# A change to a kernel

A Trainium2 kernel in Tile for eight cores. Each change is traced through the code before it is run; then its result is given, and at the end why.

## The inputs

From the reference program:

~~~python
kernel_name = 'mk_adj_ffn_d1_adj_r2_484092'
~~~

The reference program's inputs, by name, type and shape, before any split over the cores:

~~~text
x: bfloat16 [2048, 256]
adj: bfloat16 [2048, 2048]
L0_gnn_W1: bfloat16 [256, 256]
L0_gnn_b1: bfloat16 [256]
L0_gnn_W3: bfloat16 [256, 256]
L0_gnn_b3: bfloat16 [256]
L0_gnn_Wf: bfloat16 [256, 256]
L0_gnn_bf: bfloat16 [256]
L0_ffn_gate_w: bfloat16 [256, 8]
L0_ffn_W1: bfloat16 [8, 256, 1024]
L0_ffn_W2: bfloat16 [8, 1024, 256]
L0_ffn_W3: bfloat16 [8, 256, 1024]
~~~

## The kernel

This version passes the check below.

~~~python
from contextlib import ExitStack
from concourse import mybir
import concourse.bass as bass
from concourse import dve_ops
from concourse.libnrt import PhysicalAddress, get_dma_mask_from_physical, logical_to_physical_core_id
from concourse.masks import make_identity
BF = mybir.dt.bfloat16
I32 = mybir.dt.int32
FP = mybir.dt.float16
F32 = mybir.dt.float32
U32 = mybir.dt.uint32
AF = mybir.ActivationFunctionType
OP = mybir.AluOpType
ET = mybir.EngineType
GROUPS = [list(range(8))]
def input_shard_spec():
    return {"adj": (("core_a", "core_b", "hbm"), None), "x": (("core_a", "core_b", "hbm"), None),
            "L0_ffn_W1": (None, None, "hbm"), "L0_ffn_W3": (None, None, "hbm"), "L0_ffn_W2": (None, "hbm", None)}
def after(tc, late, early, why):
    tc.add_manual_dep(late.ins, early.ins.name, mybir.DependencyInfo(mybir.DependencyClass.Sync, mybir.DependencyReason.DATA), reason=why)
def core(arm, rank):
    return logical_to_physical_core_id(arm.logical - arm.logical % 8 + rank, arm.node_id_4, trn_type="TRN2")
def lanes(src, dst):
    return get_dma_mask_from_physical(src, dst)
def kernel(tc, ins, outs):
    nc = tc.nc
    pid = nc.sync.partition_id()
    with tc.sbuf_pool(name="const", bufs=1) as cp, tc.sbuf_pool(name="work", bufs=1) as wp:
        adjs = [cp.tile([128, 2, 512], BF, name=f"adj{c}") for c in range(4)]
        av = ins["adj"].rearrange("(a p) (c j) -> c p a j", p=128, c=4)
        w1 = cp.tile([128, 2, 256], BF, name="w1")
        w3 = cp.tile([128, 2, 256], BF, name="w3")
        wf = cp.tile([128, 2, 256], BF, name="wf")
        xo = cp.tile([128, 2, 256], BF, name="xo")
        bias = cp.tile([128, 3, 2], BF, name="bias")
        bfr = cp.tile([1, 256], BF, name="bfr")
        gw = cp.tile([128, 2, 8], BF, name="gw")
        W1 = [cp.tile([128, 2, 512], BF, name=f"fw1_{e}") for e in range(8)]
        W3 = [cp.tile([128, 2, 512], BF, name=f"fw3_{e}") for e in range(8)]
        W2 = [cp.tile([128, 4, 256], BF, name=f"fw2_{e}") for e in range(8)]
        def load_weights(lo, hi, behind):
            for w in range(lo, hi):
                e = w // 3
                t, nm = ((W1[e], "L0_ffn_W1"), (W3[e], "L0_ffn_W3"), (W2[e], "L0_ffn_W2"))[w % 3]
                after(tc, nc.sync.dma_start(out=t[:], in_=ins[nm][e].rearrange("(k p) h -> p k h", p=128)), behind, "weights behind the exchange")
        ident = cp.tile([128, 128], BF, name="ident")
        eps = cp.tile([128, 1], F32, name="eps")
        nhalf = cp.tile([128, 1], F32, name="nhalf")
        onesr = cp.tile([1, 128], BF, name="onesr")
        avg = cp.tile([128, 128], BF, name="avg")
        dum = cp.tile([128, 512], BF, name="dum")
        scr = cp.tile([1, 8], F32, name="scr")
        kc = cp.tile([1, 4], I32, name="kc")
        scrp = cp.tile([1, 8], F32, name="scrp")
        biasf = cp.tile([128, 3, 2], F32, name="biasf")
        gwc = cp.tile([128, 2, 8], F32, name="gwc")
        adjT = [cp.tile([128, 4, 256], BF, name=f"adjT{c}") for c in range(4)]
        gwb = cp.tile([128, 2, 2, 8], BF, name="gwb")
        x1 = cp.tile([128, 2, 256], F32, name="x1")
        xn2 = cp.tile([128, 2, 256], FP, name="xn2")
        io4 = cp.tile([128, 2, 2, 8], F32, name="io4")
        ioS = cp.tile([128, 512], FP, name="ioS")
        oh = [cp.tile([128, 512], BF, name=f"oh{i}") for i in range(2)]
        pw = [cp.tile([128, 768], FP, name=f"pw{i}") for i in range(2)]
        pwl = [cp.tile([128, 256], FP, name=f"pwl{i}") for i in range(2)]
        pwt = [cp.tile([128, 512], FP, name=f"pwt{i}") for i in range(2)]
        idf = cp.tile([128, 128], FP, name="idf")
        xs = [cp.tile([128, 2, 768], BF, name=f"xs{s}") for s in range(2)]
        ct = [cp.tile([128, 16], I32, name=f"ct{s}") for s in range(2)]
        xr = [[cp.tile([128, 2, 256], BF, name=f"xr{s}_{e}") for e in range(8)] for s in range(2)]
        ys = [cp.tile([128, 2, 768], BF, name=f"ys{s}") for s in range(2)]
        yq = cp.tile([128, 2, 512], BF, name="yq")
        yT = cp.tile([128, 4, 256], BF, name="yT")
        pwT = cp.tile([128, 4, 256], FP, name="pwT")
        ohs = [cp.tile([128, 512], BF, name=f"ohs{i}") for i in range(2)]
        pw7 = cp.tile([128, 2, 256], FP, name="pw7")
        y7 = cp.tile([128, 2, 256], BF, name="y7")
        h15 = cp.tile([128, 4, 256], BF, name="h15")
        yo = [cp.tile([128, 2, 256], BF, name=f"yo{e}") for e in range(7)]
        tri = cp.tile([128, 128], BF, name="tri")
        ones = cp.tile([128, 128], BF, name="ones")
        oa = [cp.tile([128, 8, 256], BF, name=f"oa{i}") for i in range(2)]
        ob = [cp.tile([128, 256], BF, name=f"ob{i}") for i in range(2)]
        ua = [cp.tile([128, 8, 256], FP, name=f"ua{s}") for s in range(2)]
        ga = [cp.tile([128, 8, 256], FP, name=f"ga{s}") for s in range(2)]
        u = [wp.tile([128, 256], FP, name=f"u{s}") for s in range(2)]
        g = [wp.tile([128, 256], FP, name=f"g{s}") for s in range(2)]
        def swap(stack, dst, src, stream):
            cc = stack.enter_context(tc.collective(replica_groups=GROUPS, shared_outs=dst, sems=1, stream=stream))
            def send():
                for arm in tc.SwitchCoreId([ET.Pool], n=512):
                    to = core(arm, (arm.logical % 8) ^ 1)
                    pa = PhysicalAddress.from_phys(to)
                    mask = lanes(arm.pa.phys, to)
                    for d, s in zip(dst, src):
                        cc.remote_dma(d, s, remote_sem=cc.sems[0], pid=pa.pnc, routing_id=pa.rid, dma_engine_mask=mask)
                    cc.wait_inc(cc.sems[0], len(dst) * bin(lanes(to, arm.pa.phys)).count("1"), acquire=list(dst))
            return send
        order = {ET.PE, ET.Activation, ET.DVE, ET.SP, ET.Pool}
        yr = [cp.tile([128, 2, 256], BF, name=f"yr{b}") for b in range(4)]
        with tc.psum_pool(name="ps", bufs=2) as ps, tc.manual_schedule(engines=order):
            nc.sync.dma_start(out=xo[:], in_=ins["x"].rearrange("(k p) d -> p k d", p=128))
            nc.sync.dma_start(out=w1[:], in_=ins["L0_gnn_W1"].rearrange("(k p) h -> p k h", p=128))
            for c in range(4):
                nc.sync.dma_start(out=adjs[c][:], in_=av[c])
            nc.vector.memset(scr[:], 0.0)
            nc.vector.memset(dum[:], 0.0)
            nc.scalar.activation(scr[:], scr[:], AF.Sqrt)
            nc.vector.memset(eps[:], 1e-5)
            nc.vector.memset(nhalf[:], -0.5)
            nc.vector.memset(onesr[:], 1.0)
            nc.vector.memset(ones[:], 1.0)
            nc.vector.memset(avg[:], 1.0 / 256)
            make_identity(nc, ident[:])
            it = dict(allow_small_or_imprecise_dtypes=True)
            nc.gpsimd.iota(io4[:], [[0, 2], [0, 2], [1, 8]], base=0, channel_multiplier=0, **it)
            nc.gpsimd.iota(ioS[:], [[1, 512]], base=0, channel_multiplier=0, **it)
            for j, v in enumerate((1, 2, 256, 264)):
                nc.gpsimd.memset(kc[:, j:j + 1], v)
            nc.gpsimd.affine_select(out=tri[:], in_=ones[:], pattern=[[1, 128]], compare_op=OP.is_gt, fill=0.0, base=0, channel_multiplier=-1)
            def load_small(behind):
                small = [nc.sync.dma_start(out=w3[:], in_=ins["L0_gnn_W3"].rearrange("(k p) h -> p k h", p=128))]
                for i, nm in enumerate(("L0_gnn_b1", "L0_gnn_b3", "L0_gnn_bf")):
                    small.append(nc.sync.dma_start(out=bias[:, i, :], in_=ins[nm].rearrange("(k p) -> p k", p=128)))
                small.append(nc.sync.dma_start(out=gw[:], in_=ins["L0_ffn_gate_w"].rearrange("(k p) e -> p k e", p=128)))
                small.append(nc.sync.dma_start(out=bfr[:], in_=ins["L0_gnn_bf"].rearrange("(o n) -> o n", o=1)))
                small.append(nc.sync.dma_start(out=wf[:], in_=ins["L0_gnn_Wf"].rearrange("(k p) h -> p k h", p=128)))
                for d in small:
                    after(tc, d, behind, "small weights behind u")
            def warm(n, w=512):
                for _ in range(n):
                    wm = ps.tile([128, 512], F32, name="wm", tag="B", bufs=3)
                    nc.tensor.matmul(wm[:, 0:w], dum[:, 0:128], dum[:, 0:w], start=True, stop=True)
            def warmf(n):
                for _ in range(n):
                    wm = ps.tile([128, 512], F32, name="wf", tag="A", bufs=3)
                    nc.tensor.matmul(wm[:], dum[:, 0:128], dum[:], start=True, stop=True)
            def adj_tr(c):
                tp = ps.tile([128, 4, 256], BF, name="tp", tag="B" if c == 3 else "A", bufs=3)
                for k in range(4):
                    for a in range(2):
                        nc.tensor.transpose(tp[:, k, a * 128:(a + 1) * 128], adjs[c][:, a, k * 128:(k + 1) * 128], ident[:])
                (nc.vector.tensor_copy if c % 2 else nc.scalar.copy)(adjT[c][:], tp[:])
            def spread(dst, src, stream):
                with tc.collective(replica_groups=GROUPS, shared_outs=[dst[0][:], dst[1][:]], sems=2) as cc:
                    for i in range(2):
                        cc.remote_dma_broadcast_einops(dst[i][:], src[i][:], remote_sem=cc.sems[i], repeat="R p f -> S p R f")
                    for i in range(2):
                        cc.wait_inc(cc.sems[i], 16, acquire=[dst[i][:]])
                        nc.gpsimd.memset(scrp[:], 0.0)
            def adj_mm(src, done):
                a = [[ps.tile([128, 128], F32, name=f"a{m}{i}", tag="A" if i else "C", bufs=3 if i else 2) for i in range(2)] for m in range(2)]
                first = None
                for s in range(2):
                    for i in range(2):
                        for m in range(2):
                            for r in range(8):
                                kt = 2 * r + s
                                mm = nc.tensor.matmul(a[m][i][:], src[s][:, r, m * 128:(m + 1) * 128], adjT[kt // 4][:, kt % 4, i * 128:(i + 1) * 128], start=(s == 0 and r == 0), stop=(s == 1 and r == 7))
                                first = first or mm
                            if s:
                                done(m, i, a[m][i])
                return first
            def relu(h, b):
                def done(m, i, a):
                    if m:
                        nc.scalar.activation(h[:, m, i * 128:(i + 1) * 128], a[:], AF.Relu, bias=biasf[:, b, m:m + 1])
                    else:
                        nc.vector.tensor_scalar(out=h[:, m, i * 128:(i + 1) * 128], in0=a[:], scalar1=biasf[:, b, m:m + 1], scalar2=0.0, op0=OP.add, op1=OP.max)
                return done
            warm(4)
            st = wp.tile([128, 2, 6], F32, name="st")
            mv = wp.tile([128, 2, 2], F32, name="mv")
            sd = wp.tile([128, 2], F32, name="sd")
            nb = wp.tile([128, 2], F32, name="nb")
            rs = wp.tile([128, 2], F32, name="rs")
            xT = wp.tile([128, 2, 2, 128], BF, name="xT")
            for i in range(2):
                tpc = ps.tile([128, 2, 128], BF, name="tpc", tag="A", bufs=3)
                for k in range(2):
                    nc.tensor.transpose(tpc[:, k, :], xo[:, i, k * 128:(k + 1) * 128], ident[:])
                nc.scalar.copy(xT[:, i, :, :], tpc[:])
                nc.vector.bn_stats(st[:, i, :], xo[:, i, :])
                nc.vector.bn_aggr(mv[:, i, :], st[:, i, :])
                nc.scalar.activation(sd[:, i:i + 1], mv[:, i, 1:2], AF.Sqrt, bias=eps[:])
            csb = ps.tile([128, 256], F32, name="csb", tag="B", bufs=3)
            for k in range(2):
                nc.tensor.matmul(csb[:], ones[:], w1[:, k, :], start=(k == 0), stop=(k == 1))
            for i in range(2):
                nc.vector.reciprocal(rs[:, i:i + 1], sd[:, i:i + 1])
                nc.vector.scalar_tensor_tensor(out=nb[:, i:i + 1], in0=mv[:, i, 0:1], scalar=-1.0, in1=rs[:, i:i + 1], op0=OP.mult, op1=OP.mult)
            ur = wp.tile([128, 2, 256], F32, name="ur")
            for i in range(2):
                up = ps.tile([128, 256], F32, name="up", tag="B", bufs=3)
                for k in range(2):
                    nc.tensor.matmul(up[:], xT[:, i, k, :], w1[:, k, :], start=(k == 0), stop=(k == 1))
                nc.scalar.activation(ur[:, i, :], up[:], AF.Copy, scale=rs[:, i:i + 1])
                ul = nc.vector.scalar_tensor_tensor(out=u[i][:], in0=csb[:], scalar=nb[:, i:i + 1], in1=ur[:, i, :], op0=OP.mult, op1=OP.add)
            load_small(ul)
            spread(ua, u, "u")
            for b in range(2):
                nc.gpsimd.memset(oa[b][:], 0.0)
                nc.gpsimd.memset(xs[b][:, :, 512:768], 0.0)
            for b in range(4):
                nc.gpsimd.memset(yr[b][:], 0.0)
            for c in range(4):
                adj_tr(c)
            nc.vector.tensor_copy(biasf[:], bias[:])
            h1T = wp.tile([128, 2, 256], FP, name="h1T")
            relu1 = relu(h1T, 0)
            def gpart(i):
                gp = ps.tile([128, 256], F32, name="gp", tag="B", bufs=3)
                for k in range(2):
                    nc.tensor.matmul(gp[:], h1T[:, k, i * 128:(i + 1) * 128], w3[:, k, :], start=(k == 0), stop=(k == 1))
                nc.scalar.copy(g[i][:], gp[:])
            def done1(m, i, a):
                relu1(m, i, a)
                if i and not m:
                    gpart(0)
            f1 = adj_mm(ua, done1)
            load_weights(0, 2, f1)
            gm = ps.tile([128, 8], F32, name="gm", tag="B", bufs=3)
            for k in range(2):
                nc.tensor.matmul(gm[:], avg[:], gw[:, k, :], start=(k == 0), stop=(k == 1))
            warmf(1)
            gpart(1)
            for k in range(2):
                nc.vector.tensor_sub(gwc[:, k, :], gw[:, k, :], gm[:])
            spread(ga, g, "g")
            zp = [ps.tile([128, 256], F32, name=f"zp{i}", tag="B", bufs=3) for i in range(2)]
            for i in range(2):
                nc.tensor.matmul(zp[i][:], onesr[:], bfr[:], start=True, stop=False)
            warmf(4)
            nc.vector.tensor_copy(gwb[:, :, 0, :], gwc[:])
            nc.vector.tensor_sub(gwb[:, :, 1, :], gwc[:], gwb[:, :, 0, :])
            nc.scalar.activation(scr[:], scr[:], AF.Silu)
            lp = ps.tile([128, 2, 8], F32, name="lp", tag="B", bufs=3)
            for i in range(2):
                for k in range(2):
                    for j in range(2):
                        nc.tensor.matmul(lp[:, i, :], xT[:, i, k, :], gwb[:, k, j, :], start=(i == 0 and k == 0 and j == 0), stop=False)
            nc.gpsimd.memset(h15[:], 0.0)
            nc.vector.memset(ys[0][:], 0.0)
            nc.vector.tensor_copy(idf[:], ident[:])
            for i in range(2):
                nc.vector.memset(pw[i][:, 512:768], 0.0)
            for e in range(7):
                nc.vector.memset(yo[e][:], 0.0)
            ENG = {"pe": nc.tensor, "act": nc.scalar, "dve": nc.vector}
            num = {n: [[eng.alloc_register(f"n_{n}_{s}_{e}") for e in range(8)] for s in range(2)] for n, eng in ENG.items()}
            why = "prefix sums of counts that add up to 512"
            off = {}
            shp = [[nc.tensor.shape_register(8 * s + e) for e in range(8)] for s in range(2)]
            sha, shv = ([[(eng.shape_register(16 * s + 2 * e), eng.shape_register(16 * s + 2 * e + 1)) for e in range(8)] for s in range(2)] for eng in (nc.scalar, nc.vector))
            kr = {}
            for n, eng in ENG.items():
                kr[n] = [eng.alloc_register(f"k_{n}_{j}") for j in range(4)]
                eng.load(kr[n], kc[0:1, :])
            h2T = wp.tile([128, 2, 256], FP, name="h2T")
            f2 = adj_mm(ga, relu(h2T, 1))
            load_weights(2, 14, f2)
            ttT = wp.tile([128, 2, 256], FP, name="ttT")
            tt = wp.tile([128, 2, 256], F32, name="tt")
            zt = [ps.tile([128, 2, 128], F32, name=f"zt{i}", tag="C", bufs=2) for i in range(2)]
            for i in range(2):
                for m in range(2):
                    for k in range(2):
                        nc.tensor.matmul(zt[i][:, m, :], wf[:, k, m * 128:(m + 1) * 128], h2T[:, k, i * 128:(i + 1) * 128], start=(k == 0), stop=(k == 1))
                for m in range(2):
                    nc.scalar.activation(ttT[:, m, i * 128:(i + 1) * 128], zt[i][:, m, :], AF.Tanh, bias=biasf[:, 2, m:m + 1])
                for k in range(2):
                    nc.tensor.matmul(zp[i][:], h2T[:, k, i * 128:(i + 1) * 128], wf[:, k, :], start=False, stop=(k == 1))
                nc.scalar.activation(tt[:, i, :], zp[i][:], AF.Tanh)
            for i in range(2):
                for k in range(2):
                    for j in range(2):
                        nc.tensor.matmul(lp[:, i, :], ttT[:, k, i * 128:(i + 1) * 128], gwb[:, k, j, :], start=False, stop=(i == 1 and k == 1 and j == 1))
            warmf(4)
            mx = wp.tile([128, 2, 8], F32, name="mx")
            ix = wp.tile([128, 2, 8], U32, name="ix")
            sq2 = wp.tile([128, 2], F32, name="sq2")
            nm2 = wp.tile([128, 2], F32, name="nm2")
            x1c = wp.tile([128, 2, 256], F32, name="x1c")
            ve2 = wp.tile([128, 2], F32, name="ve2")
            rsd = wp.tile([128, 2], F32, name="rsd")
            junk = wp.tile([128, 256], F32, name="junk")
            nc.vector.tensor_add(x1[:, 0, :], tt[:, 0, :], xo[:, 0, :])
            nc.gpsimd.tensor_add(x1[:, 1, :], tt[:, 1, :], xo[:, 1, :])
            for i in range(2):
                nc.vector.max(mx[:, i, :], lp[:, i, :])
            for i in range(2):
                nc.vector.max_index(ix[:, i, :], mx[:, i, :], lp[:, i, :])
            cmp = wp.tile([128, 2, 2, 16], BF, name="cmp")
            ixb = ix[:, :, 0:2].unsqueeze(3).broadcast_to([128, 2, 2, 8])
            nc.vector.tensor_tensor(out=cmp[:, :, :, 0:8], in0=io4[:], in1=ixb, op=OP.is_equal)
            nc.vector.tensor_tensor(out=cmp[:, :, :, 8:16], in0=io4[:], in1=ixb, op=OP.is_gt)
            sel = wp.tile([128, 2, 16], BF, name="sel")
            nc.vector.tensor_add(sel[:], cmp[:, :, 0, :], cmp[:, :, 1, :])
            for i in range(2):
                nc.scalar.activation(junk[:], x1[:, i, :], AF.Identity, scale=-1.0 / 256, accum_out=nm2[:, i:i + 1])
                nc.scalar.activation(junk[:], x1[:, i, :], AF.Square, bias=nm2[:, i:i + 1], accum_out=sq2[:, i:i + 1])
                nc.scalar.activation(x1c[:, i, :], x1[:, i, :], AF.Identity, bias=nm2[:, i:i + 1])
            for i in range(2):
                nc.gpsimd.tensor_scalar(out=ve2[:, i:i + 1], in0=sq2[:, i:i + 1], scalar1=1.0 / 256, scalar2=1e-5, op0=OP.mult, op1=OP.add)
                nc.gpsimd.tensor_tensor(out=rsd[:, i:i + 1], in0=ve2[:, i:i + 1], in1=nhalf[:], op=OP.pow)
                nc.scalar.activation(xn2[:, i, :], x1c[:, i, :], AF.Copy, scale=rsd[:, i:i + 1])
            ltb = sel[:, :, 8:16]
            rkp = ps.tile([128, 2, 8], F32, name="rkp", tag="B", bufs=3)
            for i in range(2):
                if i:
                    nc.tensor.matmul(rkp[:, 1, :], ones[:], sel[:, 0, 0:8], start=True, stop=False)
                nc.tensor.matmul(rkp[:, i, :], tri[:], sel[:, i, 0:8], start=(i == 0), stop=False)
                nc.tensor.matmul(rkp[:, i, :], ones[:], ltb[:, 0, :], start=False, stop=False)
                nc.tensor.matmul(rkp[:, i, :], ones[:], ltb[:, 1, :], start=False, stop=True)
            cbp = ps.tile([128, 16], F32, name="cbp", tag="B", bufs=3)
            for i in range(2):
                nc.tensor.matmul(cbp[:], ones[:], sel[:, i, :], start=(i == 0), stop=(i == 1))
            warmf(3)
            t4 = wp.tile([128, 2, 2, 8], F32, name="t4")
            nc.vector.tensor_tensor(out=t4[:], in0=cmp[:, :, :, 0:8], in1=rkp[:].unsqueeze(2).broadcast_to([128, 2, 2, 8]), op=OP.mult)
            slot = wp.tile([128, 2, 2], F32, name="slot")
            nc.vector.reduce_sum(out=slot[:], in_=t4[:], axis=mybir.AxisListType.X)
            df = wp.tile([128, 2], F32, name="df")
            nc.vector.tensor_sub(df[:], mx[:, :, 0], mx[:, :, 1])
            for i in range(2):
                nc.vector.tensor_scalar(out=oh[i][:], in0=ioS[:], scalar1=slot[:, i, 0:1], scalar2=None, op0=OP.is_equal)
            for i in range(2):
                nc.vector.scalar_tensor_tensor(out=ohs[i][:], in0=ioS[:], scalar=slot[:, i, 1:2], in1=oh[i][:], op0=OP.is_equal, op1=OP.add)
                if i == 0:
                    nc.vector.tensor_mul(df[:], df[:], rsd[:])
            nc.vector.tensor_scalar(out=ct[0][:, 0:8], in0=cbp[:, 0:8], scalar1=1.0, scalar2=None, op0=OP.max)
            nc.vector.tensor_copy(ct[0][:, 8:16], cbp[:, 8:16])
            th = wp.tile([128, 2], F32, name="th")
            w1s = wp.tile([128, 2], F32, name="w1s")
            nc.scalar.activation(th[:], df[:], AF.Tanh, scale=0.5)
            def counts(s, names=("pe", "act", "dve")):
                for n in names:
                    eng = ENG[n]
                    r = num[n][s]
                    one, two, wa, wb = kr[n]
                    eng.load(r, ct[s][0:1, 0:8])
                    if n == "pe":
                        for q in range(2):
                            eng.move_shape(shp[s][4 * q:4 * q + 4], [[(one, v), (one, one), (one, one), (one, one)] for v in r[4 * q:4 * q + 4]])
                    else:
                        sh = sha if n == "act" else shv
                        for q in range(4):
                            eng.move_shape([*sh[s][2 * q], *sh[s][2 * q + 1]], [[(one, v), (w, two), (one, one), (one, one)] for v in r[2 * q:2 * q + 2] for w in (wa, wb)])
                    if n == "dve":
                        off["dve", s] = offsets(s, ET.DVE)
            def offsets(s, et):
                return nc.values_load_multi_w_load_instructions(ct[s][0:1, 8:16], engines=[et], min_val=0, max_val=512, skip_runtime_bounds_check_because=why)[1]
            nc.vector.tensor_scalar(out=w1s[:], in0=th[:], scalar1=-0.5, scalar2=0.5, op0=OP.mult, op1=OP.add)
            xp = [ps.tile([128, 512], F32, name=f"xp{k}", tag="C", bufs=2) for k in range(2)]
            for i in range(2):
                for k in range(2):
                    nc.tensor.matmul(xp[k][:], xn2[:, i, k * 128:(k + 1) * 128], ohs[i][:], start=(i == 0), stop=(i == 1))
            counts(0, ("pe",))
            for q in range(2):
                nc.scalar.copy(xs[0][:, 0, q * 256:(q + 1) * 256], xp[0][:, q * 256:(q + 1) * 256])
                lastx = nc.vector.tensor_copy(xs[0][:, 1, q * 256:(q + 1) * 256], xp[1][:, q * 256:(q + 1) * 256])
            load_weights(14, 24, lastx)
            for i in range(2):
                nc.scalar.activation(pwt[i][:], ohs[i][:], AF.Copy, scale=w1s[:, i:i + 1])
            counts(0, ("act", "dve"))
            def dyn(t, s):
                return t.shape_from_register(s)
            def region(b):
                s, e = blocks[b]
                if e:
                    n, eng = ("dve", nc.vector) if b < 3 else ("pool", nc.gpsimd)
                    eng.tensor_copy(xr[s][e][:], xs[s][:, :, bass.ds(off[n, s][e], 256)])
            hT = {}
            def pq(b, js=(0, 1)):
                s, e = blocks[b]
                rhs = xr[s][e][:] if e else xs[s][:, :, 0:256]
                if b not in hT:
                    hT[b] = wp.tile([128, 4, 256], BF, name="hT", tag="hT", bufs=4) if b < 15 else h15
                sa, sv = sha[s][e], shv[s][e]
                for j in js:
                    pp = ps.tile([128, 2, 256], F32, name="pp", tag="A", bufs=3)
                    qq = ps.tile([128, 2, 256], F32, name="qq", tag="B", bufs=3)
                    for t, W in ((pp, W1), (qq, W3)):
                        for a in range(2):
                            h = 2 * j + a
                            for k in range(2):
                                nc.tensor.matmul(dyn(t[:, a, :], shp[s][e]), W[e][:, k, h * 128:(h + 1) * 128], dyn(rhs[:, k, :], shp[s][e]), start=(k == 0), stop=(k == 1))
                    sl = wp.tile([128, 2, 264], F32, name="sl", tag="sl", bufs=4)
                    nc.scalar.activation(dyn(sl[:, :, 0:256], sa[1]), dyn(pp[:], sa[0]), AF.Silu)
                    nc.vector.custom_op(dve_ops.TENSOR_MUL_SAT, out=dyn(hT[b][:, 2 * j:2 * j + 2, :], sv[0]), in0=dyn(qq[:], sv[0]), in1=dyn(sl[:, :, 0:256], sv[1]), s0=3.0e38, s1=-3.0e38)
            def down(b):
                s, e = blocks[b]
                yp = ps.tile([128, 2, 256], F32, name="yp", tag="C", bufs=2)
                for k in range(2):
                    for h in range(4):
                        nc.tensor.matmul(dyn(yp[:, k, :], shp[s][e]), W2[e][:, h, k * 128:(k + 1) * 128], dyn(hT[b][:, h, :], shp[s][e]), start=(h == 0), stop=(h == 3))
                nc.scalar.activation(dyn(landing(b)[:], sha[s][e][0]), dyn(yp[:], sha[s][e][0]), AF.Copy)
            def landing(b):
                s, e = blocks[b]
                return yr[b % 4] if s else yo[e]
            def pack(b):
                s, e = blocks[b]
                nc.vector.tensor_copy(ys[s][:, :, bass.ds(off["dve", s][e], 256)], landing(b)[:])
            def turn(y, yt, first):
                for q in range(2):
                    for s in range(2):
                        for k in range(2):
                            c = 2 * q + s
                            nc.tensor.matmul(yt[q][:, s, k * 128:(k + 1) * 128], y[:, k, c * 128:(c + 1) * 128], ident[:], start=(first and s == 0 and k == 0), stop=(not first and s == 1 and k == 1))
            blocks = [(0, e) for e in range(3)] + [(1, e) for e in range(8)] + [(0, e) for e in range(3, 8)]
            def mix2(i, q):
                nc.vector.scalar_tensor_tensor(out=pw[i][:, 256 * q:256 * q + 256], in0=oh[i][:, 256 * q:256 * q + 256], scalar=th[:, i:i + 1], in1=pwt[i][:, 256 * q:256 * q + 256], op0=OP.mult, op1=OP.add)
            def weigh(dst, src, evac):
                tw = ps.tile([128, 2, 256], FP, name="tw", tag="C", bufs=2)
                for s in range(2):
                    for i in range(2):
                        nc.tensor.transpose(tw[:, s, i * 128:(i + 1) * 128], src[i][:, s * 128:(s + 1) * 128], idf[:])
                evac(dst, tw[:])
            def weigh_half(q):
                weigh(pwT[:, 2 * q:2 * q + 2, :], [t[:, 256 * q:256 * q + 256] for t in pw], nc.vector.tensor_copy)
            def regions(lo, hi):
                for b in range(lo, hi):
                    region(b)
            def cut_last():
                for i in range(2):
                    nc.vector.tensor_copy(pwl[i][:], pw[i][:, bass.ds(off["dve", 0][7], 256)])
            beside = {0: [(mix2, 0, 0), (mix2, 1, 0)], 2: [(mix2, 0, 1), (mix2, 1, 1), (weigh_half, 0)], 5: [(weigh_half, 1)], 6: [(cut_last,)], 7: [(weigh, pw7[:], pwl, nc.vector.tensor_copy), (regions, 11, 16)]}
            with ExitStack() as stack:
                send = swap(stack, [ct[1][:], xs[1][:, 0, 0:512], xs[1][:, 1, 0:512]], [ct[0][:], xs[0][:, 0, 0:512], xs[0][:, 1, 0:512]], "x")
                region(1)
                send()
            warmf(2)
            off["pool", 1] = offsets(1, ET.Pool)
            off["pool", 0] = offsets(0, ET.Pool)
            def block(b):
                if b == 3:
                    counts(1)
                pq(b)
                if b == 0:
                    region(2)
                if b >= 2:
                    down(b - 2)
                if 3 <= b < 14:
                    pack(b - 3)
                for f, *a in beside.get(b, ()):
                    f(*a)
            regions(3, 11)
            for b in range(11):
                block(b)
            with ExitStack() as stack:
                send = swap(stack, [yq[:, 0, :], yq[:, 1, :]], [ys[1][:, 0, 0:512], ys[1][:, 1, 0:512]], "y")
                block(11)
                block(12)
                pack(10)
                send()
            pq(13)
            down(11)
            pack(11)
            pq(14)
            down(12)
            pack(12)
            pq(15, (0,))
            down(13)
            pack(13)
            down(14)
            pack(14)
            pq(15, (1,))
            yt = [ps.tile([128, 2, 256], F32, name="yt", tag=tag, bufs=3) for tag in ("A", "B")]
            turn(yq, yt, True)
            turn(ys[0], yt, False)
            yd = [ps.tile([128, 256], F32, name=f"yd{t}", tag="C", bufs=2) for t in range(2)]
            for t in range(2):
                for h in range(4):
                    nc.tensor.matmul(yd[t][:], h15[:, h, t * 128:(t + 1) * 128], W2[7][:, h, :], start=(h == 0), stop=(h == 3))
            nc.scalar.copy(yT[:, 0:2, :], yt[0][:])
            nc.vector.tensor_copy(yT[:, 2:4, :], yt[1][:])
            nc.scalar.copy(y7[:, 0, :], yd[0][:])
            nc.vector.tensor_copy(y7[:, 1, :], yd[1][:])
            op = [ps.tile([128, 256], F32, name=f"op{i}", tag="A", bufs=3) for i in range(2)]
            for i in range(2):
                for s in range(4):
                    nc.tensor.matmul(op[i][:], pwT[:, s, i * 128:(i + 1) * 128], yT[:, s, :], start=(s == 0), stop=False)
                for t in range(2):
                    nc.tensor.matmul(op[i][:], pw7[:, t, i * 128:(i + 1) * 128], y7[:, t, :], start=False, stop=(t == 1))
                nc.vector.tensor_add(ob[i][:], op[i][:], x1[:, i, :])
        parts = ((0, 0, 32), (0, 32, 64), (0, 64, 128), (1, 0, 64), (1, 64, 128))
        with tc.collective(replica_groups=GROUPS, shared_outs=[oa[0][:], oa[1][:]], sems=5, stream="last") as cc:
            for arm in tc.SwitchCoreId([ET.Pool], n=512):
                r = arm.logical % 8
                if r:
                    to = core(arm, 0)
                    pa = PhysicalAddress.from_phys(to)
                    for j, (i, lo, hi) in enumerate(parts):
                        cc.remote_dma(oa[i][lo:hi, r, :], ob[i][lo:hi, :], remote_sem=cc.sems[j], pid=pa.pnc, routing_id=pa.rid, dma_engine_mask=lanes(arm.pa.phys, to))
                else:
                    tot = sum(bin(lanes(core(arm, q), arm.pa.phys)).count("1") for q in range(1, 8))
                    cc.wait_entry_barrier(synchronizes=[oa[0][:], oa[1][:]])
                    for j, (i, lo, hi) in enumerate(parts):
                        cc.wait_inc(cc.sems[j], tot, acquire=[oa[i][lo:hi, :, :]])
                        nc.gpsimd.memset(scrp[:], 0.0)
        ov = outs[0].rearrange("(r a p) d -> a p r d", r=8, p=128)
        with tc.manual_schedule(engines={ET.SP, ET.Activation}):
            for i in range(2):
                nc.scalar.dma_start(out=ov[i][:, 0, :], in_=ob[i][:])
            with tc.If(pid == 0):
                for i, lo, hi in parts:
                    nc.sync.dma_start(out=ov[i][lo:hi, 1:8, :], in_=oa[i][lo:hi, 1:8, :])
~~~

## The check

Each version is built for the chip and then run in the instruction-level simulator with its race detector on. The run must end, and the outputs must be finite and agree with the reference within bounds. A version can fail by a data race, a semaphore race, a deadlock, NaN or inf, wrong values, a read of memory that it has not written, or a refusal by the build. The simulator fills memory that was never written with NaN and refuses most reads of bytes that still belong to an earlier tile. Tile gives a tile its slot at its first write; tiles of one tag take their slots in the order in which the code first writes them, while other ready work may be reordered; a deadlock over slots is found when the kernel is built.

## Change 1, to the kernel above

~~~diff
--- before.py
+++ after.py
@@ -61,8 +61,7 @@
         io4 = cp.tile([128, 2, 2, 8], F32, name="io4")
         ioS = cp.tile([128, 512], FP, name="ioS")
         oh = [cp.tile([128, 512], BF, name=f"oh{i}") for i in range(2)]
-        pw = [cp.tile([128, 768], FP, name=f"pw{i}") for i in range(2)]
-        pwl = [cp.tile([128, 256], FP, name=f"pwl{i}") for i in range(2)]
+        pw = [cp.tile([128, 512], FP, name=f"pw{i}") for i in range(2)]
         pwt = [cp.tile([128, 512], FP, name=f"pwt{i}") for i in range(2)]
         idf = cp.tile([128, 128], FP, name="idf")
         xs = [cp.tile([128, 2, 768], BF, name=f"xs{s}") for s in range(2)]
@@ -70,12 +69,11 @@
         xr = [[cp.tile([128, 2, 256], BF, name=f"xr{s}_{e}") for e in range(8)] for s in range(2)]
         ys = [cp.tile([128, 2, 768], BF, name=f"ys{s}") for s in range(2)]
         yq = cp.tile([128, 2, 512], BF, name="yq")
-        yT = cp.tile([128, 4, 256], BF, name="yT")
+        yT = [cp.tile([128, 2, 256] if q == 0 else [128, 1, 256], BF, name=f"yT{q}") for q in range(3)]
         pwT = cp.tile([128, 4, 256], FP, name="pwT")
         ohs = [cp.tile([128, 512], BF, name=f"ohs{i}") for i in range(2)]
-        pw7 = cp.tile([128, 2, 256], FP, name="pw7")
-        y7 = cp.tile([128, 2, 256], BF, name="y7")
         h15 = cp.tile([128, 4, 256], BF, name="h15")
+        hw = cp.tile([128, 4, 768], BF, name="hw")
         yo = [cp.tile([128, 2, 256], BF, name=f"yo{e}") for e in range(7)]
         tri = cp.tile([128, 128], BF, name="tri")
         ones = cp.tile([128, 128], BF, name="ones")
@@ -240,10 +238,9 @@
                     for j in range(2):
                         nc.tensor.matmul(lp[:, i, :], xT[:, i, k, :], gwb[:, k, j, :], start=(i == 0 and k == 0 and j == 0), stop=False)
             nc.gpsimd.memset(h15[:], 0.0)
+            nc.gpsimd.memset(hw[:, :, 256:512], 0.0)
             nc.vector.memset(ys[0][:], 0.0)
             nc.vector.tensor_copy(idf[:], ident[:])
-            for i in range(2):
-                nc.vector.memset(pw[i][:, 512:768], 0.0)
             for e in range(7):
                 nc.vector.memset(yo[e][:], 0.0)
             ENG = {"pe": nc.tensor, "act": nc.scalar, "dve": nc.vector}
@@ -388,6 +385,8 @@
                     sl = wp.tile([128, 2, 264], F32, name="sl", tag="sl", bufs=4)
                     nc.scalar.activation(dyn(sl[:, :, 0:256], sa[1]), dyn(pp[:], sa[0]), AF.Silu)
                     nc.vector.custom_op(dve_ops.TENSOR_MUL_SAT, out=dyn(hT[b][:, 2 * j:2 * j + 2, :], sv[0]), in0=dyn(qq[:], sv[0]), in1=dyn(sl[:, :, 0:256], sv[1]), s0=3.0e38, s1=-3.0e38)
+                    if b == 15:
+                        nc.vector.tensor_copy(hw[:, 2 * j:2 * j + 2, bass.ds(off["dve", 0][7], 256)], h15[:, 2 * j:2 * j + 2, :])
             def down(b):
                 s, e = blocks[b]
                 yp = ps.tile([128, 2, 256], F32, name="yp", tag="C", bufs=2)
@@ -401,12 +400,10 @@
             def pack(b):
                 s, e = blocks[b]
                 nc.vector.tensor_copy(ys[s][:, :, bass.ds(off["dve", s][e], 256)], landing(b)[:])
-            def turn(y, yt, first):
-                for q in range(2):
-                    for s in range(2):
-                        for k in range(2):
-                            c = 2 * q + s
-                            nc.tensor.matmul(yt[q][:, s, k * 128:(k + 1) * 128], y[:, k, c * 128:(c + 1) * 128], ident[:], start=(first and s == 0 and k == 0), stop=(not first and s == 1 and k == 1))
+            def turn(y, first):
+                for c in range(4):
+                    for k in range(2):
+                        nc.tensor.matmul(slab(c)[:, k * 128:(k + 1) * 128], y[:, k, c * 128:(c + 1) * 128], ident[:], start=(first and c != 1 and k == 0), stop=(not first and c == 1 and k == 1))
             blocks = [(0, e) for e in range(3)] + [(1, e) for e in range(8)] + [(0, e) for e in range(3, 8)]
             def mix2(i, q):
                 nc.vector.scalar_tensor_tensor(out=pw[i][:, 256 * q:256 * q + 256], in0=oh[i][:, 256 * q:256 * q + 256], scalar=th[:, i:i + 1], in1=pwt[i][:, 256 * q:256 * q + 256], op0=OP.mult, op1=OP.add)
@@ -421,10 +418,7 @@
             def regions(lo, hi):
                 for b in range(lo, hi):
                     region(b)
-            def cut_last():
-                for i in range(2):
-                    nc.vector.tensor_copy(pwl[i][:], pw[i][:, bass.ds(off["dve", 0][7], 256)])
-            beside = {0: [(mix2, 0, 0), (mix2, 1, 0)], 2: [(mix2, 0, 1), (mix2, 1, 1), (weigh_half, 0)], 5: [(weigh_half, 1)], 6: [(cut_last,)], 7: [(weigh, pw7[:], pwl, nc.vector.tensor_copy), (regions, 11, 16)]}
+            beside = {0: [(mix2, 0, 0), (mix2, 1, 0)], 2: [(mix2, 0, 1), (mix2, 1, 1), (weigh_half, 0)], 5: [(weigh_half, 1)], 7: [(regions, 11, 16)]}
             with ExitStack() as stack:
                 send = swap(stack, [ct[1][:], xs[1][:, 0, 0:512], xs[1][:, 1, 0:512]], [ct[0][:], xs[0][:, 0, 0:512], xs[0][:, 1, 0:512]], "x")
                 region(1)
@@ -465,23 +459,22 @@
             down(14)
             pack(14)
             pq(15, (1,))
-            yt = [ps.tile([128, 2, 256], F32, name="yt", tag=tag, bufs=3) for tag in ("A", "B")]
-            turn(yq, yt, True)
-            turn(ys[0], yt, False)
-            yd = [ps.tile([128, 256], F32, name=f"yd{t}", tag="C", bufs=2) for t in range(2)]
+            yt = [ps.tile([128, 2, 256], F32, name="yt0", tag="A", bufs=3)] + [ps.tile([128, 1, 256], F32, name=f"yt{q}", tag="B", bufs=3) for q in (1, 2)]
+            def slab(c):
+                return yt[0][:, c, :] if c < 2 else yt[c - 1][:, 0, :]
+            turn(yq, True)
+            turn(ys[0], False)
             for t in range(2):
                 for h in range(4):
-                    nc.tensor.matmul(yd[t][:], h15[:, h, t * 128:(t + 1) * 128], W2[7][:, h, :], start=(h == 0), stop=(h == 3))
-            nc.scalar.copy(yT[:, 0:2, :], yt[0][:])
-            nc.vector.tensor_copy(yT[:, 2:4, :], yt[1][:])
-            nc.scalar.copy(y7[:, 0, :], yd[0][:])
-            nc.vector.tensor_copy(y7[:, 1, :], yd[1][:])
+                    nc.tensor.matmul(yt[1 + t][:, 0, :], hw[:, h, 256 + 128 * t:384 + 128 * t], W2[7][:, h, :], start=False, stop=(h == 3))
+            nc.scalar.copy(yT[0][:], yt[0][:])
+            nc.vector.tensor_copy(yT[1][:], yt[1][:])
+            nc.scalar.copy(yT[2][:], yt[2][:])
             op = [ps.tile([128, 256], F32, name=f"op{i}", tag="A", bufs=3) for i in range(2)]
-            for i in range(2):
-                for s in range(4):
-                    nc.tensor.matmul(op[i][:], pwT[:, s, i * 128:(i + 1) * 128], yT[:, s, :], start=(s == 0), stop=False)
-                for t in range(2):
-                    nc.tensor.matmul(op[i][:], pw7[:, t, i * 128:(i + 1) * 128], y7[:, t, :], start=False, stop=(t == 1))
+            for s in range(4):
+                for i in range(2):
+                    nc.tensor.matmul(op[i][:], pwT[:, s, i * 128:(i + 1) * 128], yT[0][:, s, :] if s < 2 else yT[s - 1][:, 0, :], start=(s == 0), stop=(s == 3))
+            for i in range(2):
                 nc.vector.tensor_add(ob[i][:], op[i][:], x1[:, i, :])
         parts = ((0, 0, 32), (0, 32, 64), (0, 64, 128), (1, 0, 64), (1, 64, 128))
         with tc.collective(replica_groups=GROUPS, shared_outs=[oa[0][:], oa[1][:]], sems=5, stream="last") as cc:
~~~

### Trace

1. The hunks in order.
 - Hunk 1: `pw` shrinks from 768 to 512 columns and `pwl` is deleted.
 - Hunk 2: `yT` becomes three tiles (`[128,2,256]` and two `[128,1,256]`), `pw7` and `y7` go, and `hw` `[128,4,768]` BF arrives.
 - Hunk 3: a Pool memset of `hw[:, :, 256:512]` is added, and the memset of `pw[i][:, 512:768]` goes.
 - Hunk 4: in `pq`, for b == 15, a DVE copy moves `h15` rows into `hw` at `off["dve", 0][7]`.
 - Hunk 5: `turn` is rewritten over c = 0..3 with `slab(c)`, with new start and stop terms.
 - Hunk 6: `cut_last` and the `weigh` of `pw7` go. `beside` keeps `(regions, 11, 16)`.
 - Hunk 7: there is one `yt` bank of tag A and two of tag B, the two `yd` tiles of tag C go, expert 7's down projection lands in `yt[1+t]`, there are three evacuations, and the op loop has s outside i.

2. `pw` readers. `mix2` writes columns 256q to 256q+256 for q = 0, 1, which is 0..511. `weigh_half` reads the same columns. The only reader past 512 was `cut_last`, through `ds(off,256)`, and it is deleted with `pwl`. `weigh` keeps one caller. No read of `pwl`, `pw7` or `y7` remains in the printed code after the diff. This closes.

3. Which bytes of `hw` are read, and who writes them? The reads are `hw[:, h, 256 + 128 * t:384 + 128 * t]`: columns 256..383 for t=0 and 384..511 for t=1, for h = 0..3. The memset covers exactly 256..511 of all four rows. The copy covers off..off+255 of rows 0..1 (j=0) and 2..3 (j=1). Every read byte is therefore written, whatever off is. Columns outside 256..511 may stay NaN but are never read.

4. Can expert 7 start below 256, so that its columns fall outside the window? `sel` adds two one-hot rows per token (the top two of eight). With the two top indices distinct, expert 7 has at most one entry per token, and a core has 256 tokens (`for i in range(2)` of 128 partitions). Its count n7 is at most 256. The counts sum to 512, so off7 = 512 − n7 lies in 256..512. With n7 = 64, off7 = 448: columns 448..511 hold the 64 results and 256..447 hold the memset zeros. With n7 = 256, off7 = 256 and the window is filled. With n7 = 0, off7 = 512, and the single column forced by `op=OP.max` lands at 512, unread. The upper bound is 512 + 256 = 768, the width of `hw`. This closes.

5. Does the copy read unwritten parts of `h15`? `nc.gpsimd.memset(h15[:], 0.0)` writes all of it, and the dynamic `custom_op` writes rows 2j, 2j+1 for n7 columns before the copy of the same rows. The columns past n7 are zero.

6. Is the copy ordered? It depends on the `custom_op` just ahead of it on the same engine. The Trainium skill warns that the Vector engine's drain does not make a same-engine read-after-write safe, so a semaphore is needed. Tile tracks accesses to `h15` and emits the wait; `manual_schedule` fixes only the order. The write to `hw` follows the Pool memset (WAW across engines) and precedes the PE reads, both on the tracked tile `hw`. A dynamic slice written by DVE and then read at static columns by PE is the `pack` and `turn` shape of `ys`. The copy is SBUF to SBUF bf16 with one input, legal for DVE, and its register offset belongs to `ET.DVE`.

7. Is `off["dve", 0][7]` loaded? `counts(0, ("act", "dve"))` runs before any block. The register now lives to block 15, but `off["dve", 0][3..6]` already live to `pack(14)`, and at `counts(1)` (b == 3) the old code also held entry 7 for `cut_last` at b == 6. The number live at that point is unchanged.

8. Written bits in `turn(yq, True)`.
 - c=0, k=0 has start=True in the bank of `yt[0]`: its bits are cleared and columns 0..127 written. c=0, k=1 writes columns 128..255 with bits clear, so it overwrites. c=1 writes 256..511 with start False, overwriting too.
 - c=2, k=0 starts the bank of `yt[1]` and k=1 overwrites its second half. c=3 does so in `yt[2]`.
 - Does the start at c=2 clear `yt[0]`? The Trainium skill's PSUM page gives the zero region as one 2 KiB bank, and PSUM tiles are padded to a bank. It does not.

9. `turn(ys[0], False)` has no start anywhere, so all eight matmuls accumulate on set bits. Stop falls at c=1, k=1, the last write of `yt[0]`. For `yt[1]` and `yt[2]` the group stays open, and the four h matmuls add over all 256 columns, stopping at h=3. All 256 bits are set by then. No missing or second start is found.

10. Values. `turn` gives out[slot, d] = y[d, slot]. The new matmul gives out[slot, d] as the sum over h of `hw[:, h, slot]` times `W2[7][:, h, :]`, the same layout. t=0 is slots 256..383 = slab 2 = `yt[1]`; t=1 is 384..511 = slab 3 = `yt[2]`. Does `ys[0]` already hold something at expert 7's slots? The last pack is `pack(14)`, (0, 6): it writes `yo[6]`, zero past its count, at off6. For n6 ≥ 1 the slots from off7 on are zero. For n6 = 0 one stray column would land at off7, but the removed code read that same column through `pwT`, so the result is not altered by the change. `pwT` already weights all 512 slots, so the separate `pw7` sum is replaced exactly.

11. Slots and banks. The tags need A 3 + B 3 + C 2 = 8 banks. Tag A ends pp15j0, pp15j1, `yt0`, `op0`, `op1`: `yt0` takes pp14j1's slot, `op0` pp15j0's, `op1` pp15j1's. Tag B ends qq15j0, qq15j1, `yt1`, `yt2`: `yt1` takes qq14j1's slot and `yt2` qq15j0's. Does PE wait on something behind itself? qq15j0 is released by the first `custom_op`. DVE then does copy j0, `pack(13)`, `pack(14)`, `custom_op` j1, copy j1; their PE inputs `down(13)`, `down(14)` and `pq(15, (1,))` all precede `turn` on PE. No cycle appears.

12. Evacuation. ACT copies `yt[0]` while PE may write `yt[1]` or `yt[2]`, which are different banks, so no collision. DVE copies `yt[1]` and ACT copies `yt[2]`, each ordered after its last matmul by tracking. Shapes match: 2×256 and 1×256.

13. Final loop. s=0,1 read `yT[0][:, s, :]`; s=2 reads `yT[1]`; s=3 reads `yT[2]`. `op0` and `op1` sit in separate banks, each with start at s=0 and stop at s=3, so interleaving clears no foreign bits. The adds into `ob` follow.

14. Python names: `slab` is defined before the first call of `turn`, which resolves it as a closure; `yt` exists then. SBUF growth is 6144 − 4096 = 2048 bytes per partition. The named tiles add up to roughly 196 KB against about 212,992 usable bytes, so space closes.

15. Weighing: no fault was found. The riskiest new access is the PE read of `hw[:, h, 256..511]`, part memset and part register-offset copy. It is closed by `nc.gpsimd.memset(hw[:, :, 256:512], 0.0)` together with off7 = 512 − n7 ≥ 256. The remaining risk is an unseen builder check. The forecast is a pass.

Verdict before the run: it passes the check (chance of passing: 90 in 100).

### Result

The version passed the check.

## Why change 1 passed

A near version read memory that it had not written, or went out of bounds:

~~~text
concourse.bass_interp.WorkerFailure: Worker process crashed during simulation: 1 (exit code 1), 2 (exit code 1), 3 (exit code 1), 4 (exit code 1), 5 (exit code 1), 6 (exit code 1), 7 (exit code 1), 8 (exit code 1)
Worker 1 raised RuntimeError: Attempt to read data for psum tensor qq_4978 (id: 124) accessed memory that's potentially conflicting with
- tp_351 (line 137, id: 13)
- gp_446 (line 210, id: 21)
~~~

From that version to this one (the hunks that bear on the fault; one other is left out):

~~~diff
--- before.py
+++ after.py
@@ -73,6 +73,6 @@
         pwT = cp.tile([128, 4, 256], FP, name="pwT")
         ohs = [cp.tile([128, 512], BF, name=f"ohs{i}") for i in range(2)]
-        h15 = cp.tile([128, 4, 768], BF, name="h15")
-        sl15 = [cp.tile([128, 2, 264], F32, name=f"sl15_{j}") for j in range(2)]
+        h15 = cp.tile([128, 4, 256], BF, name="h15")
+        hw = cp.tile([128, 4, 768], BF, name="hw")
         yo = [cp.tile([128, 2, 256], BF, name=f"yo{e}") for e in range(7)]
         tri = cp.tile([128, 128], BF, name="tri")
@@ -239,6 +239,5 @@
                         nc.tensor.matmul(lp[:, i, :], xT[:, i, k, :], gwb[:, k, j, :], start=(i == 0 and k == 0 and j == 0), stop=False)
             nc.gpsimd.memset(h15[:], 0.0)
-            for j in range(2):
-                nc.vector.memset(sl15[j][:], 0.0)
+            nc.gpsimd.memset(hw[:, :, 256:512], 0.0)
             nc.vector.memset(ys[0][:], 0.0)
             nc.vector.tensor_copy(idf[:], ident[:])
@@ -384,10 +383,9 @@
                             for k in range(2):
                                 nc.tensor.matmul(dyn(t[:, a, :], shp[s][e]), W[e][:, k, h * 128:(h + 1) * 128], dyn(rhs[:, k, :], shp[s][e]), start=(k == 0), stop=(k == 1))
-                    sl = wp.tile([128, 2, 264], F32, name="sl", tag="sl", bufs=4) if b < 15 else sl15[j]
+                    sl = wp.tile([128, 2, 264], F32, name="sl", tag="sl", bufs=4)
                     nc.scalar.activation(dyn(sl[:, :, 0:256], sa[1]), dyn(pp[:], sa[0]), AF.Silu)
+                    nc.vector.custom_op(dve_ops.TENSOR_MUL_SAT, out=dyn(hT[b][:, 2 * j:2 * j + 2, :], sv[0]), in0=dyn(qq[:], sv[0]), in1=dyn(sl[:, :, 0:256], sv[1]), s0=3.0e38, s1=-3.0e38)
                     if b == 15:
-                        nc.vector.tensor_tensor(out=h15[:, 2 * j:2 * j + 2, bass.ds(off["dve", 0][7], 256)], in0=qq[:], in1=sl[:, :, 0:256], op=OP.mult)
-                    else:
-                        nc.vector.custom_op(dve_ops.TENSOR_MUL_SAT, out=dyn(hT[b][:, 2 * j:2 * j + 2, :], sv[0]), in0=dyn(qq[:], sv[0]), in1=dyn(sl[:, :, 0:256], sv[1]), s0=3.0e38, s1=-3.0e38)
+                        nc.vector.tensor_copy(hw[:, 2 * j:2 * j + 2, bass.ds(off["dve", 0][7], 256)], h15[:, 2 * j:2 * j + 2, :])
             def down(b):
                 s, e = blocks[b]
@@ -469,5 +467,5 @@
             for t in range(2):
                 for h in range(4):
-                    nc.tensor.matmul(yt[1 + t][:, 0, :], h15[:, h, 256 + 128 * t:384 + 128 * t], W2[7][:, h, :], start=False, stop=(h == 3))
+                    nc.tensor.matmul(yt[1 + t][:, 0, :], hw[:, h, 256 + 128 * t:384 + 128 * t], W2[7][:, h, :], start=False, stop=(h == 3))
             nc.scalar.copy(yT[0][:], yt[0][:])
             nc.vector.tensor_copy(yT[1][:], yt[1][:])
~~~

The easiest place to break was the step from a product that covers only n7 columns to a PE read that covers 256 fixed columns of `hw`.

In this version `custom_op` reads `qq` and `sl` through `dyn(...)`, so only the counted columns that the matmuls `dyn(t[:, a, :], shp[s][e])` wrote are touched. It writes into `h15`, zeroed whole by `nc.gpsimd.memset(h15[:], 0.0)`. The SBUF copy then moves 256 initialised columns to `off["dve", 0][7]`, and `nc.gpsimd.memset(hw[:, :, 256:512], 0.0)` fills the window below that offset. The memset covers the whole window, so every column that PE reads was written whatever the offset; off7 = 512 − n7, at least 256, keeps expert 7's results inside that window.

The near version multiplied straight into `h15` with `in0=qq[:]`, all 256 columns. The matmuls into `qq` wrote only the counted ones, and the rest of the bank still belonged to earlier tiles of its tag. The message names `qq_4978` as the tensor read, and `tp_351` and `gp_446` as the earlier owners; both can carry tag B (`adj_tr` with c == 3, `gpart`). Zeroing `sl15` could not help, because the refused operand was PSUM. The rule comes from the message and the stated check: most reads of bytes that still belong to an earlier tile are refused.

On a chip. No chip run of this version is shown, and a pass in the simulator leaves that open.

The trace in hindsight. The forecast was right. Steps 3, 4 and 5 decided it: the window of `hw`, the bound on off7, and the zeroed `h15` behind the copy. The trace did not remark that `custom_op` reads `qq` only through `dyn`, the point on which the near version broke.

Step 11's slots recount correctly: with three slots per tag, `yt0` takes pp14j1's slot, `op0` pp15j0's and `op1` pp15j1's in tag A, and `yt1` takes qq14j1's and `yt2` qq15j0's in tag B.

Step 14's "roughly 196 KB" is printed without its sum, but the named tiles recount to 195,964 bytes per partition before padding; the growth recounts as 2048 bytes (6144 added for `hw`; 4096 removed, 1024 each from `pw`, `pwl`, `pw7` and `y7`; `yT` keeps its 2048). The pass settles space and the builder doubt.

To carry over. When a dynamically sized PSUM result is moved into a fixed window for a full-width read, check that the PSUM read is limited to the written columns, and that a memset or another write to the same tile covers whatever part of the window the move leaves.
